# A change to a kernel

A Trainium2 kernel in raw Bass. Each change is traced through the code before it is run; then its result is given, and at the end why.

## The inputs

The reference program's inputs, by name, type and shape:

~~~text
x: float32 [1250, 768]
src: int32 [20000]
dst: int32 [20000]
L0_gnn_W1: float32 [768, 768]
L0_gnn_att_src1: float32 [768]
L0_gnn_att_dst1: float32 [768]
L0_gnn_b1: float32 [768]
L0_gnn_W2: float32 [768, 768]
L0_gnn_att_src2: float32 [768]
L0_gnn_att_dst2: float32 [768]
L0_gnn_b2: float32 [768]
L1_gnn_W1: float32 [768, 2048]
L1_gnn_a1_src: float32 [4, 512]
L1_gnn_a1_dst: float32 [4, 512]
L1_gnn_b1: float32 [2048]
L1_gnn_W2: float32 [2048, 768]
L1_gnn_a2_src: float32 [1, 768]
L1_gnn_a2_dst: float32 [1, 768]
L1_gnn_b2: float32 [768]
~~~

## The kernel

This version passes the check below. Parts that the changes do not touch are left out, as marked.

~~~python
import concourse.bass as bass
from concourse import mybir
from contextlib import ExitStack
N, E, D, HEADS, HID = 1250, 20000, 768, 4, 512
T = 125
NT = N // T
PAIRS = NT // 2
KD = D // 128
KH = HID // 128
HALF = D // 2
CP = 2 * T
CH = 4
EC = CH * T
NS = E // EC
NEG = -3.0e38
SLOPE = 0.2
EPS = 1e-5
AC = 2 * HEADS
HW0, HW1 = D + 2, HID + 2
NATT = 3 + HEADS
LAST = NATT - 1
def gnn(nc, x, src, dst, W1a, s1a, d1a, b1a, W2a, s2a, d2a, b2a, W1b, s1b, d1b, b1b, W2b, s2b, d2b, b2b, out):
    f32, f32r, bf16, f16 = mybir.dt.float32, mybir.dt.float32r, mybir.dt.bfloat16, mybir.dt.float16
    i32, u16 = mybir.dt.int32, mybir.dt.uint16
    ALU, ACT, AX = mybir.AluOpType, mybir.ActivationFunctionType, mybir.AxisListType
    ctx = ExitStack()
    with ctx:
        def sb(name, shape, dt):
            return ctx.enter_context(nc.sbuf_tensor(name, shape, dt))
        def sem(name):
            return ctx.enter_context(nc.semaphore(name))
        def pair(name):
            return [sem(name + "0"), sem(name + "1")]
        mask_dram = nc.dram_tensor("mask_dram", (N, N), bf16).ap()
        h2_dram = nc.dram_tensor("h2_dram", (N, D), f32).ap()
        x1_dram = nc.dram_tensor("x1_dram", (N, D), f32).ap()
        CT = sb("CT", [128, NT * N], u16)
# ... lines 38 to 40 left out
        nat = sb("nat", [128, 2, D], f32)
        hb = sb("hb", [128, 2 * NT * HW0], f32r)
        ring = sb("ring", [128, 2, D], f32)
        P = sb("P", [128, NT, CP], f32)
# ... lines 45 to 50 left out
        stage = sb("stage", [128, 2, D], f32)
# ... lines 52 to 55 left out
        wc_raw = sb("wc_raw", [128, KD * (2 + AC)], f32)
        acol = sb("acol", [128, 3, NT, 2 * HEADS], f32)
        mtile = sb("mtile", [128, 2], f32)
        started = sb("started", [128, 4], f32)
        wct = sb("wct", [128, 2], f32)
        M = sb("M", [128, NT], f32)
        asc = sb("asc", [128, 2, NT], f32)
        pc = sb("pc", [128, 4, 2], f32)
        col = sb("col", [128, 2, 6], f32)
        rstd = sb("rstd", [128, 2], f32)
        expo = sb("expo", [128, 1], f32)
        tab = sb("tab", [1, 3 * NT], i32)
        h0_hi = hb[:, 0:NT * HW0].rearrange("p (s f) -> p s f", f=HW0)
        h0_lo = hb[:, NT * HW0:2 * NT * HW0].rearrange("p (s f) -> p s f", f=HW0)
        h1_hi = hb[:, 0:NT * HW1].rearrange("p (s f) -> p s f", f=HW1)
        h1_lo = hb[:, NT * HW1:2 * NT * HW1].rearrange("p (s f) -> p s f", f=HW1)
        TAIL = 2 * NT * HW1
        WA, WB, WC = KD * (D + 2), KD * (HID + AC), KH * (D + 2)
        w0_hi = wb[:, 0:WA].rearrange("p (k f) -> p k f", f=D + 2)
# ... lines 75 to 81 left out
        iota = flatP[:, 0:625].bitcast(f16)
# ... lines 83 to 85 left out
        oh_dst = [flat_stage[:, 1250 + 63 * q:1250 + 63 * (q + 1)].bitcast(f16) for q in range(CH)] + [brow[:, 625:688].bitcast(f16)]
        zeros = flatP[:, 2001:2064].bitcast(f16)
        ecol = ring[:, 0, 0:2 * CH * NS].rearrange("p (q c) -> p q c", q=2 * CH)
        edge = ring[:, 1, 0:64]
        selfcol = ring[:, 1, 64:64 + NT]
        C = [arow[:, :], attv[:, :, :].rearrange("p n f -> p (n f)")[:, 0:N]]
# ... lines 92 to 95 left out
        ps_o = ctx.enter_context(nc.psum_tensor("ps_o", [128, 4, 512], f32))
        ps_h2 = ctx.enter_context(nc.psum_tensor("ps_h2", [128, 2, 512], f32))
        ps_t = ctx.enter_context(nc.psum_tensor("ps_t", [128, 512], f32))
        ps_a = ctx.enter_context(nc.psum_tensor("ps_a", [128, 512], f32))
        ps_c = ps_o[:, 0:3, :].rearrange("p b f -> p (b f)")
        ps_ct = [ps_h2[:, 0, :], ps_h2[:, 1, :], ps_t[:, :]]
        s_edges, s_x_const, s_conv, s_const = sem("s_edges"), sem("s_x_const"), sem("s_conv"), sem("s_const")
        s_etr, s_ecol, s_prep, s_tabps, s_tab = sem("s_etr"), sem("s_ecol"), sem("s_prep"), sem("s_tabps"), sem("s_tab")
        s_ltr, s_iota = sem("s_ltr"), sem("s_iota")
        s_oh, s_used, s_self, s_cdone = sem("s_oh"), sem("s_used"), sem("s_self"), sem("s_cdone")
        s_cev, s_mk, s_mst, s_ctr, s_ctev = sem("s_cev"), sem("s_mk"), pair("s_mst"), sem("s_ctr"), sem("s_ctev")
        s_wst, s_att, s_whi, s_wlo, s_wcol, s_wcs, s_hcol = (pair("s_wst"), sem("s_att"), sem("s_whi"), sem("s_wlo"), sem("s_wcol"),
                                                                 sem("s_wcs"), sem("s_hcol"))
        s_nat, s_tr, s_thi, s_tlo, s_tuse = pair("s_nat"), sem("s_tr"), sem("s_thi"), sem("s_tlo"), sem("s_tuse")
        s_oev, s_hhi, s_ones = sem("s_oev"), sem("s_hhi"), sem("s_ones")
        s_ml, s_mx, s_mcol = pair("s_ml"), sem("s_mx"), sem("s_mcol")
        s_diag, s_row, s_rev, s_as = sem("s_diag"), sem("s_row"), sem("s_rev"), sem("s_as")
        s_pc, s_pdiag, s_prow, s_prev = sem("s_pc"), sem("s_pdiag"), sem("s_prow"), sem("s_prev")
        s_arg, s_exp, s_p, s_phi, s_plo, s_agg = sem("s_arg"), sem("s_exp"), sem("s_p"), sem("s_phi"), sem("s_plo"), sem("s_agg")
# ... lines 115 to 117 left out
        s_sum, s_mean, s_sq, s_var, s_pow, s_fin, s_xst = (sem("s_sum"), sem("s_mean"), sem("s_sq"), sem("s_var"),
                                                           sem("s_pow"), sem("s_fin"), pair("s_xst"))
        FINAL = (1, LAST)
        def head(j): return j - 2 if 2 <= j < LAST else None
        def h_phase(j): return j not in FINAL
        def hw(j): return HID if head(j) is not None else D
        def ky(j): return KH if head(j) is not None else KD
        def tb(j): return 0 if j == 0 else 2 * NT + 2 * NT * head(j)
        def tg(j): return tb(j) + NT
        def ob(j): return {0: 0, 1: 2 * NT, LAST: 3 * NT + 2 * NT * HEADS}[j] if head(j) is None else 3 * NT + 2 * NT * head(j)
        def og(j): return ob(j) + (NT if h_phase(j) else 0)
        def ahead(j): return j > 2 and j != LAST
        def hh(j): return j * NT
        def h2b(j): return 0 if j == 0 else (1 + head(j)) * NT
        AS = {j: acol[0:T, min(j, 1) if j < 2 else (1 if j < LAST else 2), :, :] for j in range(NATT)}
        AS[0], AS[1] = acol[0:T, 0, :, 0:2], acol[0:T, 0, :, 2:4]
        AS[LAST] = acol[0:T, 2, :, 0:2]
        def as_of(j): return AS[j][:, :, 0 if head(j) is None else 2 * head(j)]
        def ad_of(j): return AS[j][:, :, 1 if head(j) is None else 2 * head(j) + 1]
        events = []
        def event(key, w, n, k0, c0, width, hi=None, lo=None, att=None, raw=None, ring=True):
            prev = events[-1] if events else None
            e = dict(key=key, w=w, n=n, k0=k0, c0=c0, width=width, hi=hi, lo=lo, att=att, raw=raw, ring=ring, prev=prev,
                     first=sum(e["n"] for e in events),
                     att_first=sum(1 for e in events if e["att"]),
                     col_first=sum(2 * e["n"] for e in events if e["att"]),
                     hi_first=sum(e["n"] for e in events if e["hi"] is not None),
                     own_first=sum(e["n"] for e in events if e["att"] and e["hi"] is not None),
                     slot_first=[sum(e["n"] // 2 if e["ring"] else e["n"] * (1 - q) for e in events) for q in range(2)])
            events.append(e)
        RAW1 = 2 * KD
        def att1(g):
            event("W1b_att%d" % g, W1b, KD, 0, HID * g, HID, att=(s1b, d1b, g), raw=lambda c: RAW1 + AC * c + 2 * g)
# ... lines 151 to 160 left out
        EV = {e["key"]: e for e in events}
        def done(key): return EV[key]["first"] + EV[key]["n"]
        AT = {("H", 0): ("W1b_att1", "W2a_att", "W1b_att2"), ("G", 0): (None, "W1b_att3", "W1b_att0"), ("G", 1): (None, "W1b0", None)}
# ... lines 164 to 167 left out
        def weights_at(chunk, phase, j, i, u, points=(0, 1, 2), halves=False):
            at = AT.get((phase, j))
            if isinstance(at, str):
                if 1 in points and (u == 1 or halves) and not (isinstance(i, int) and i == PAIRS - 1):
                    chunk(at, i, None, *((u,) if halves else ()))
            elif at:
                if not isinstance(i, int):
                    if 1 in points:
                        chunk(at[1], i - 1, u)
                elif at[0 if i == 0 else 2]:
                    for c in [3 * u + point for point in points]:
                        chunk(at[0 if i == 0 else 2], c // 2, c % 2)
        def number(ev, h, q):
            return 2 * h + q if ev["ring"] else h
        def w_free(key):
            if key == "W1a": return 0
            if key == "W2a": return NT
            if key == "W1b0": return 2 * NT
            g = int(key[3:])
            return 2 * NT + 2 * NT * g if key.startswith("W2b") else 2 * NT + 2 * NT * (g - 1) + NT
        BIAS = [b1a, b2a] + [b1b] * HEADS + [b2b]
        ROUNDS = [(0, 4), (4, 4), (8, 2)]
        NROW = len(ROUNDS)
        def rl_final(j): return 0 if j == 1 else HEADS * PAIRS
        def rl_head(j): return head(j) * PAIRS
        BACK = [stage[0:T, 0, :], stage[0:T, 1, :], attv[0:T, 0, :], attv[0:T, 1, :], nat[0:T, 0, :], nat[0:T, 1, :]]
        def back(t): return ring[0:T, t % 2, :] if t >= NT - 2 else BACK[t % len(BACK)]
        def back_loads(j, t): return (0 if j == 1 else 1 + (t % len(BACK) < NT - 2 - len(BACK))) + t // len(BACK) + 1
        EARLY = 3
        def hst(j): return 0 if j == 0 else (1 + head(j)) * PAIRS
        def pairs(eng, body, after_first=None, before_last=None):
            body(0)
            if after_first:
                after_first()
            with eng.Fori(1, PAIRS - 1, 1) as i:
                body(i)
            if before_last:
                before_last()
            body(PAIRS - 1)
        def rows(i, u): return bass.ds(i * CP + u * T, T)
        def tile_of(i, u): return bass.ds(2 * i + u, 1)
        block = ctx.enter_context(nc.Block())
        @block.sync
        def _(sp):
            sp.dma_start(dst_i, dst.rearrange("(c e) -> c e", e=EC)).then_inc(s_edges, 16)
            sp.dma_start(src_i, src.rearrange("(c e) -> c e", e=EC)).then_inc(s_edges, 16)
            def chunk(key, h, q):
                ev = EV[key]
                w, c = ev["width"], number(ev, h, q)
                if ev["att"] and isinstance(h, int) and c == 0:
                    vectors(ev)
                g = ev["first"] + c
                if not isinstance(h, int) or not ev["ring"] or (ev["prev"] and not ev["prev"]["ring"]):
                    sp.wait_ge(s_wlo, g)
                elif g >= 2:
                    sp.wait_ge(s_wlo, g - 1)
                rows_ = bass.ds(128 * (ev["k0"] + c), 128)
                sp.dma_start(stage[:, q or 0, 0:w], ev["w"][rows_, ev["c0"]:ev["c0"] + w]).then_inc(s_wst[q or 0], 16)
            def vectors(ev):
                va, vd, g = ev["att"]
                if ev["col_first"]:
                    sp.wait_ge(s_wcol, ev["col_first"])
                for n, v in enumerate((va, vd)):
                    row = v.rearrange("(a f) -> a f", a=1) if g is None else v[g:g + 1, :]
                    w = ev["width"]
                    sp.dma_start(attv[:, n, 0:w], row.broadcast_to([128, w])).then_inc(s_att, 16)
            def bias(j):
                if j:
                    sp.wait_ge(s_oev, og(j - 1) + NT)
                else:
                    sp.wait_ge(s_cdone, NT)
                w = hw(j)
                b = BIAS[j][w * head(j):w * (head(j) + 1)] if head(j) is not None else BIAS[j]
                sp.dma_start(brow[:, 0:w], b.rearrange("(a f) -> a f", a=1).broadcast_to([128, w])).then_inc(s_b, 16)
            def mask_load(j, i, u):
                if not (isinstance(i, int) and j == 0 and i == 0):
                    sp.wait_ge(s_mx, NT * j + 2 * i + u - 1)
                sp.dma_start(mask[0:T, u, :], mask_dram[rows(i, u), :]).then_inc(s_ml[u], 16)
# ... lines 246 to 253 left out
            def load_back(j, t):
                sp.wait_ge(s_hst[t % 2], 16 * (hst(j - 1) + t // 2 + 1))
                if t == 0:
                    sp.wait_ge(s_wlo, done("W1b_att0" if j == 1 else "W2b%d" % (HEADS - 1)))
                if t == 4:
                    sp.wait_ge(s_tr, 2 * (tg(j - 1) + NT))
                if t >= len(BACK):
                    sp.wait_ge(s_split, NT * (j == LAST) + t - len(BACK) + 1)
                sp.dma_start(back(t), h2_dram[T * t:T * (t + 1), :]).then_inc(s_back[t % len(BACK)], 16)
            def vectors_before_loop(phase, j):
                at = AT.get((phase, j))
                if at and not isinstance(at, str) and at[1] and EV[at[1]]["att"]:
                    vectors(EV[at[1]])
            for j in range(NATT):
                def in_h(i):
                    for u in range(2):
                        if ahead(j):
                            mask_load(j, i, u)
                    for u in range(2):
                        weights_at(chunk, "H", j, i, u)
                def in_g(i):
                    for u in range(2):
                        if not ahead(j) and not (isinstance(i, int) and i == PAIRS - 1):
                            mask_load(j, i + 1, u)
                    for u in range(2):
                        weights_at(chunk, "G", j, i, u)
# ... lines 280 to 295 left out
            for u in range(2):
                sp.wait_ge(s_hst[u], 16 * (1 + HEADS) * PAIRS)
                sp.wait_ge(s_xst[u], 16 * 2 * PAIRS)
        @block.gpsimd
        def _(pool):
# ... lines 301 to 310 left out
            g.iota(edge[:, 11:12], pattern=[[1, 1]], base=1, channel_multiplier=1, allow_small_or_imprecise_dtypes=True)
            pool.wait_ge(s_iota, 2)
            g.affine_select(out=ident[:, :], in_=ident[:, :], compare_op=ALU.not_equal, fill=1.0, base=0,
                            pattern=[[-1, 128]], channel_multiplier=1)
            g.affine_select(out=edge[0:NT, 20:30], in_=edge[0:NT, 20:30], compare_op=ALU.is_gt, fill=0.0, base=0,
                            pattern=[[1, NT]], channel_multiplier=-1).then_inc(s_const, 1)
            def load_tile(srcd, j, i, u):
                t = tb(j) + 2 * i + u
                if not (j == 0 and isinstance(i, int) and i == 0):
                    pool.wait_ge(s_tr, 2 * (t - 1))
                pool.dma_start(nat[0:T, u, :], srcd[rows(i, u), :]).then_inc(s_nat[u], 16)
            def h2_load(j, i, u):
                pool.wait_ge(s_hst[u], 16 * (hst(j) + i))
                pool.dma_start(ring[0:T, u, :], h2_dram[rows(i, u), :]).then_inc(s_rl[u], 16)
            def h2_store(j, i, u):
                pool.wait_ge(s_h2ev, h2b(j) + 2 * i + u + 1)
                pool.dma_start(h2_dram[rows(i, u), :], ring[0:T, u, :]).then_inc(s_hst[u], 16)
            for j in range(NATT):
                f = NT * (j == LAST)
                if h_phase(j):
                    if j == 2:
                        for u in range(2):
                            pool.wait_ge(s_xst[u], 16 * PAIRS)
                    pairs(pool, lambda i: [load_tile(x if j == 0 else x1_dram, j, i, u) for u in range(2)
                                           if not (ahead(j) and isinstance(i, int) and i == 0)])
                    more = head(j) is not None and head(j) > 0
                    if more:
                        for u in range(2):
                            h2_load(j, 0, u)
                    def step(i):
                        for u in range(2):
                            if isinstance(i, int) and i == PAIRS - 1 and ahead(j + 1):
                                load_tile(x1_dram, j + 1, 0, u)
                            h2_store(j, i, u)
                            if more and not (isinstance(i, int) and i == PAIRS - 1):
                                h2_load(j, i + 1, u)
                    pairs(pool, step)
                else:
                    def res_load(i, u):
                        if isinstance(i, int) and i == 0:
                            pool.wait_ge(s_split, f + NT)
                            pool.wait_ge(s_hst[u], 16 * (hst(j - 1) + PAIRS))
                        pool.dma_start(ring[0:T, u, :], (x if j == 1 else x1_dram)[rows(i, u), :]).then_inc(s_rl[u], 16)
                    for u in range(2):
                        res_load(0, u)
                    def finish(i):
                        for u in range(2):
                            n = f + 2 * i + u
                            pool.wait_ge(s_var, n + 1)
                            g.tensor_tensor(rstd[0:T, u:u + 1], col[0:T, u, 5:6], expo[0:T, :], ALU.pow).then_inc(s_pow, 1)
                            if not (isinstance(i, int) and i == PAIRS - 1):
                                res_load(i + 1, u)
                            pool.wait_ge(s_fin, n + 1)
                            pool.dma_start((x1_dram if j == 1 else out)[rows(i, u), :], nat[0:T, u, :]).then_inc(s_xst[u], 16)
                    pairs(pool, finish)
        @block.scalar
        def _(act):
            a = nc.scalar.activation
            def chunk(key, h, q):
                ev = EV[key]
                c = number(ev, h, q)
                if ev["hi"] is None:
                    return
                if isinstance(h, int) and c == 0:
                    free(key)
                act.wait_ge(s_wst[q or 0], 16 * (ev["slot_first"][q or 0] + h + 1))
                o = ev["hi"][:, c, 0:ev["width"]] if isinstance(h, int) else \
                    ev["hi"][:, bass.ds(c, 1), 0:ev["width"]].rearrange("p a f -> p (a f)")
                a(o, stage[:, q or 0, 0:ev["width"]], ACT.Copy).then_inc(s_whi, 1)
            def free(key):
                if w_free(key):
                    act.wait_ge(s_tuse, w_free(key))
                if key == "W2b0":
                    act.wait_ge(s_agg, 2 * NT)
            def free_before_loop(phase, j):
                at = AT.get((phase, j))
                if at and not isinstance(at, str) and at[1] and EV[at[1]]["hi"] is not None:
                    free(at[1])
            def transposed(t, u, K, func, rounds=(0, 1)):
                n = K // 2
                for r in rounds:
                    act.wait_ge(s_tr, 2 * t + r + 1)
                    if r == 0 and not (isinstance(t, int) and t < 2):
                        act.wait_ge(s_tuse, t - 1)
                    a(tr_hi[:, u, n * r:n * (r + 1), :], ps_t[:, 0:n * T].rearrange("p (k n) -> p k n", n=T), func)\
                        .then_inc(s_thi, 1)
            def h_tile(j, i, u):
                t = tb(j) + 2 * i + u
                w = hw(j)
                h = h0_hi if w == D else h1_hi
                act.wait_ge(s_tuse, t + 1)
                if w == D:
                    o = h[0:T, tile_of(i, u), 0:D].rearrange("p a (b f) -> p (a b) f", b=2)
                    a(o, ps_o[0:T, 2 * u:2 * u + 2, 0:HALF], ACT.Copy).then_inc(s_hhi, 1)
                else:
                    o = h[0:T, tile_of(i, u), 0:w].rearrange("p a (b f) -> p (a b) f", b=2)
                    a(o, ps_o[0:T, 2 * u:2 * u + 2, 0:w // 2], ACT.Copy).then_inc(s_hhi, 1)
            def row(j, k):
                rr = NROW * j + k
                t0, n = ROUNDS[k]
                act.wait_ge(s_row, rr + 1)
                a(arow[0:T, T * t0:T * (t0 + n)], ps_h2[0:T, rr % 2, 0:T * n], ACT.Copy).then_inc(s_rev, 1)
            def pair_row(j, i):
                act.wait_ge(s_prow, PAIRS * j + i + 1)
                if not (isinstance(i, int) and i == 0 and j == 0):
                    act.wait_ge(s_arg, NT * (PAIRS * j + i))
                a(prow[0:T, :, :], ps_a[0:T, 0:2 * CP].rearrange("p (a c) -> p a c", a=2), ACT.Copy).then_inc(s_prev, 1)
            def exps(j, i, half):
                for s in range(PAIRS * half, PAIRS * (half + 1)):
                    act.wait_ge(s_arg, NT * (PAIRS * j + i) + s + 1)
                    a(P[0:T, s, :], P[0:T, s, :], ACT.Exp, bias=asc[0:T, 1, s:s + 1]).then_inc(s_exp, 1)
            def p_high(j, i, u):
                p = NT * j + 2 * i + u
                act.wait_ge(s_p, NT * (PAIRS * j + i + 1))
                if not (isinstance(i, int) and i == 0 and j == 0):
                    act.wait_ge(s_agg, p - 1)
                a(p_hi[0:T, u, :, :], P[0:T, :, T * u:T * (u + 1)], ACT.Copy).then_inc(s_phi, 1)
            def split_high(j, tiles):
                for t in tiles:
                    if t == 0:
                        act.wait_ge(s_agg, NT * j)
                    if t < NT - 2:
                        act.wait_ge(s_back[t % len(BACK)], 16 * back_loads(j, t))
                    else:
                        act.wait_ge(s_h2ev, h2b(j - 1) + t + 1)
                    a(h0_hi[0:T, t, 0:D], back(t), ACT.Copy).then_inc(s_hhi, 1)
            def evac(j, i, u):
                n = NT * j + 2 * i + u
                if j in FINAL:
                    f = NT * (j == LAST) + 2 * i + u
                    act.wait_ge(s_mean, f + 1)
                    a(junk[0:T, :], nat[0:T, u, :], ACT.Square, bias=col[0:T, u, 3:4], accum_out=col[0:T, u, 4:5])\
                        .then_inc(s_sq, 1)
                elif head(j) is not None:
                    act.wait_ge(s_oev, og(j) + 2 * i + u + 1)
                    a(junk[0:T, 0:HID], nat[0:T, u, 0:HID], ACT.Exp).then_inc(s_eexp, 1)
            def aggregate(j):
                if not ahead(j):
# ... lines 449 to 457 left out
                def body(i):
                    peeled = isinstance(i, int)
                    more = not (peeled and i == PAIRS - 1)
                    for u, before in ((0, (i - 1, 1)), (1, (i, 0))):
                        has = not (peeled and i == 0 and u == 0)
                        tt = tg(j) + 2 * before[0] + before[1] if j not in FINAL and has else None
                        if j in FINAL:
                            if u == 0 and more:
                                pair_row(j, i + 1)
                            if has:
                                evac(j, *before)
                            if more:
                                exps(j, i + 1, u)
                            if u == 1 and more:
                                p_high(j, i + 1, 0)
                                p_high(j, i + 1, 1)
                            weights_at(chunk, "G", j, i, u)
                            continue
                        if has:
                            evac(j, *before)
                        if tt is not None:
# ... lines 479 to 484 left out
                            transposed(tt, before[1], ky(j), func, (1,))
                        weights_at(chunk, "G", j, i, u)
                        if u == 0 and more:
                            exps(j, i + 1, 0)
                        if u == 1 and more:
                            p_high(j, i + 1, 0)
                            p_high(j, i + 1, 1)
                pairs(act, body, lambda: free_before_loop("G", j))
                evac(j, PAIRS - 1, 1)
                if j not in FINAL:
                    transposed(tg(j) + NT - 1, 1, ky(j), func)
            def counts_out(t):
                for r, (t0, n) in enumerate(ROUNDS):
                    rr = 3 * t + r
                    act.wait_ge(s_ctr, rr + 1)
                    a(CT3[0:T, t0:t0 + n, T * t:T * (t + 1)],
                      ps_ct[r][0:T, 0:n * T].rearrange("p (n c) -> p n c", c=T), ACT.Copy).then_inc(s_ctev, 1)
            for c in range(KD):
                chunk("W1a", c // 2, c % 2)
            for t in range(NT):
                if t >= 2:
                    act.wait_ge(s_mk, t - 1)
                act.wait_ge(s_cdone, t + 1)
                a(C[t % 2][0:T, :], ps_c[0:T, 0:N], ACT.Copy).then_inc(s_cev, 1)
                if t:
# ... lines 510 to 547 left out
        def _(dve):
            v = nc.vector
            def chunk(key, h, q, half=None):
# ... lines 551 to 555 left out
                if ev["att"] and half != 1:
                    dve.wait_ge(s_att, 32 * (ev["att_first"] + 1))
                    for n in range(2):
# ... lines 559 to 566 left out
                        v.tensor_tensor_reduce(out=junk[:, 0:w], in0=stage[:, u, 0:w], in1=attv[:, n, 0:w], scale=1.0, scalar=0.0,
                                               op0=ALU.mult, op1=ALU.add, accum_out=wct[:, n:n + 1]).then_inc(s_wcol, 1)
                if half == 0:
                    return
                if ev["hi"] is not None:
                    dve.wait_ge(s_whi, ev["hi_first"] + c + 1)
                    ins = v.tensor_tensor(at(ev["lo"], 0, w), stage[:, u, 0:w], at(ev["hi"], 0, w).bitcast(f32), ALU.subtract)
# ... lines 574 to 579 left out
                        v.tensor_copy(at(ev["hi"], w, w + 2), wct[:, :]).then_inc(s_wcs, 1)
                        dve.wait_ge(s_wcs, ev["own_first"] + c + 1)
                        ins = v.tensor_tensor(at(ev["lo"], w, w + 2), wct[:, :], at(ev["hi"], w, w + 2).bitcast(f32), ALU.subtract)
                ins.then_inc(s_wlo, 1)
            def columns(hi, lo, w, raw, n, last, count):
                dve.wait_ge(s_wlo, done(last))
                r = wc_raw[:, raw:raw + KD * n].rearrange("p (k c) -> p k c", c=n)
                v.tensor_copy(hi[:, :, w:w + n], r).then_inc(s_hcol, 1)
                dve.wait_ge(s_hcol, count + 1)
                v.tensor_tensor(lo[:, :, w:w + n], r, hi[:, :, w:w + n].bitcast(f32), ALU.subtract).then_inc(s_hcol, 1)
            def low(t, u, K, relu, rounds=(0, 1)):
                n = K // 2
                for r in rounds:
                    dve.wait_ge(s_thi, 2 * t + r + 1)
                    o = tr_lo[:, u, n * r:n * (r + 1), :]
                    p = ps_t[:, 0:n * T].rearrange("p (k n) -> p k n", n=T)
                    h = tr_hi[:, u, n * r:n * (r + 1), :].bitcast(f32)
                    if relu:
                        v.scalar_tensor_tensor(out=o, in0=p, scalar=0.0, in1=h, op0=ALU.max, op1=ALU.subtract)\
                            .then_inc(s_tlo, 1)
                    else:
                        v.tensor_tensor(o, p, h, ALU.subtract).then_inc(s_tlo, 1)
            def h_low(j, i, u):
                w = hw(j)
                dve.wait_ge(s_hhi, hh(j) + 2 * i + u + 1)
                if w == D:
                    def v3(t): return t[0:T, tile_of(i, u), 0:D].rearrange("p a (b f) -> p (a b) f", b=2)
                    v.tensor_tensor(v3(h0_lo), ps_o[0:T, 2 * u:2 * u + 2, 0:HALF], v3(h0_hi).bitcast(f32),
                                    ALU.subtract).then_inc(s_oev, 1)
                else:
                    def v2(t): return t[0:T, tile_of(i, u), 0:w].rearrange("p a (b f) -> p (a b) f", b=2)
                    v.tensor_tensor(v2(h1_lo), ps_o[0:T, 2 * u:2 * u + 2, 0:w // 2], v2(h1_hi).bitcast(f32),
                                    ALU.subtract).then_inc(s_oev, 1)
            def a_cols(j, where, i, u):
                if where == "H":
                    to, c, p = AS[j], (2 if j == 0 else AC), ps_o[0:T, 2 * u + 1, hw(j) // 2:hw(j) // 2 + (2 if j == 0 else AC)]
                else:
                    to, c, p = AS[1 if j == 0 else LAST], 2, ps_h2[0:T, 1, HALF:HALF + 2]
                o = to[:, tile_of(i, u), 0:c].rearrange("p a c -> p (a c)")
                if where == "G" and head(j):
                    v.tensor_tensor(o, o, p, ALU.add)
                else:
                    v.tensor_copy(o, p)
            def diag(j, k):
                rr = NROW * j + k
                t0, n = ROUNDS[k]
                o = flatP[0:T, 500 * k:500 * k + n * T].rearrange("p (n c) -> p n c", c=T)
                if j and k == 0:
                    dve.wait_ge(s_plo, NT * j)
                v.tensor_tensor(o, ident[0:T, 0:T].unsqueeze(1).broadcast_to([T, n, T]),
                                as_of(j)[:, t0:t0 + n].unsqueeze(2).broadcast_to([T, n, T]), ALU.mult).then_inc(s_diag, 1)
            def scaled(j):
                if j:
                    dve.wait_ge(s_arg, NT * PAIRS * j)
                    dve.wait_ge(s_exp, NT * PAIRS * j)
                v.tensor_scalar(asc[0:T, 0, :], as_of(j), 1.0 - SLOPE, None, ALU.mult)
                v.tensor_scalar(asc[0:T, 1, :], as_of(j), SLOPE, None, ALU.mult).then_inc(s_as, 1)
            def maxes(j, i, u):
                n = NT * j + 2 * i + u
                if isinstance(i, int) and i == 0 and u == 0:
                    dve.wait_ge(s_rev, NROW * (j + 1))
                dve.wait_ge(s_ml[u], 16 * (PAIRS * j + i + 1))
                v.memset(started[0:T, u:u + 1], 0.0)
                v.tensor_tensor_reduce(out=mask[0:T, u, :], in0=arow[0:T, :], in1=mask[0:T, u, :],
                                       scale=1.0, scalar=NEG, op0=ALU.add, op1=ALU.max,
                                       accum_out=mtile[0:T, u:u + 1]).then_inc(s_mx, 1)
                if ahead(j):
                    dve.wait_ge(s_mx, n + 1)
                    v.tensor_copy(M[0:T, tile_of(i, u)], mtile[0:T, u:u + 1]).then_inc(s_mcol, 1)
# ... lines 649 to 666 left out
            def pair_diag(j, i):
                n = PAIRS * j + i
                dve.wait_ge(s_pc, 4 * n + 4)
                if isinstance(i, int) and i == 0:
                    dve.wait_ge(s_row, NROW * (j + 1))
                else:
                    dve.wait_ge(s_plo, NT * j + 2 * i)
                v.tensor_tensor(flatP[0:T, 0:2 * CP].rearrange("p (n c) -> p n c", c=T),
                                ident[0:T, 0:T].unsqueeze(1).broadcast_to([T, 4, T]),
                                pc[0:T, 2:4, :].rearrange("p a c -> p (a c)").unsqueeze(2).broadcast_to([T, 4, T]), ALU.mult)\
                    .then_inc(s_pdiag, 1)
            def args(j, i, half):
                if half == 0:
                    if isinstance(i, int) and i == 0:
                        dve.wait_ge(s_as, j + 1)
                    dve.wait_ge(s_prev, PAIRS * j + i + 1)
                for s in range(PAIRS * half, PAIRS * (half + 1)):
                    v.scalar_tensor_tensor(out=P[0:T, s, :], in0=prow[0:T, 0, :], scalar=asc[0:T, 0, s:s + 1],
                                           in1=prow[0:T, 1, :], op0=ALU.add, op1=ALU.max).then_inc(s_arg, 1)
            def counts(j, i, half):
                for s in range(PAIRS * half, PAIRS * (half + 1)):
                    dve.wait_ge(s_exp, NT * (PAIRS * j + i) + s + 1)
                    v.scalar_tensor_tensor(out=P[0:T, s, :], in0=P[0:T, s, :], scalar=1.0,
                                           in1=CT3[0:T, s, bass.ds(i * CP, CP)], op0=ALU.min, op1=ALU.mult).then_inc(s_p, 1)
            def p_low(j, i, u):
                p = NT * j + 2 * i + u
                dve.wait_ge(s_phi, p + 1)
                v.tensor_tensor(p_lo[0:T, u, :, :], P[0:T, :, T * u:T * (u + 1)], p_hi[0:T, u, :, :].bitcast(f32),
                                ALU.subtract).then_inc(s_plo, 1)
            def norm(j, i, u):
# ... lines 697 to 699 left out
                if j >= 2:
                    v.tensor_scalar(col[0:T, u, 0:1], ps_o[0:T, 2 * u + 1, w:w + 1], 1e-16, None, ALU.add).then_inc(s_den, 1)
                    dve.wait_ge(s_den, n - 2 * NT + 1)
                    v.reciprocal(col[0:T, u, 1:2], col[0:T, u, 0:1]).then_inc(s_rd, 1)
                else:
                    v.reciprocal(col[0:T, u, 1:2], ps_o[0:T, 2 * u + 1, w:w + 1]).then_inc(s_rd, 1)
                dve.wait_ge(s_rd, n + 1)
                if isinstance(i, int) and i == 0 and u == 0:
                    dve.wait_ge(s_b, 16 * (j + 1))
                if j in FINAL and not (isinstance(i, int) and i == 0 and j == 1):
                    if not (isinstance(i, int) and i == 0):
                        dve.wait_ge(s_xst[u], 16 * (PAIRS * (j == LAST) + i))
                v3 = lambda t: t.rearrange("p (b f) -> p b f", b=2)
                v.scalar_tensor_tensor(out=v3(nat[0:T, u, 0:2 * w]), in0=ps_o[0:T, 2 * u:2 * u + 2, 0:w], scalar=col[0:T, u, 1:2],
                                       in1=v3(brow[0:T, 0:2 * w]), op0=ALU.mult, op1=ALU.add).then_inc(s_oev, 1)
            def split_low(j, tiles):
                if j in FINAL:
                    for t in tiles:
                        dve.wait_ge(s_hhi, hh(j) + t + 1)
                        v.tensor_tensor(h0_lo[0:T, t, 0:D], back(t), h0_hi[0:T, t, 0:D].bitcast(f32), ALU.subtract).then_inc(s_split, 1)
            def stage1(j, i, u):
                norm(j, i, u)
                if j in FINAL:
                    f = NT * (j == LAST) + 2 * i + u
                    dve.wait_ge(s_oev, og(j) + 2 * i + u + 1)
                    dve.wait_ge(s_rl[u], 16 * (rl_final(j) + i + 1))
                    v.scalar_tensor_tensor(out=nat[0:T, u, :], in0=nat[0:T, u, :], scalar=1.0, in1=ring[0:T, u, :],
                                           op0=ALU.mult, op1=ALU.add, accum_out=col[0:T, u, 2:3]).then_inc(s_sum, 1)
                    dve.wait_ge(s_sum, f + 1)
                    v.tensor_scalar(col[0:T, u, 3:4], col[0:T, u, 2:3], -1.0 / D, None, ALU.mult).then_inc(s_mean, 1)
            def stage2(j, i, u):
                if j in FINAL:
                    f = NT * (j == LAST) + 2 * i + u
                    dve.wait_ge(s_sq, f + 1)
                    v.tensor_scalar(col[0:T, u, 5:6], col[0:T, u, 4:5], 1.0 / D, EPS, ALU.mult, ALU.add).then_inc(s_var, 1)
                elif head(j) is not None:
                    e = NT * (j - 2) + 2 * i + u
                    dve.wait_ge(s_eexp, e + 1)
                    v.tensor_scalar(junk[0:T, 0:HID], junk[0:T, 0:HID], 1.0, -1.0, ALU.min, ALU.add).then_inc(s_emin, 1)
                    dve.wait_ge(s_emin, e + 1)
                    v.scalar_tensor_tensor(out=nat[0:T, u, 0:HID], in0=nat[0:T, u, 0:HID], scalar=0.0, in1=junk[0:T, 0:HID],
                                           op0=ALU.max, op1=ALU.add).then_inc(s_y, 1)
            def stage3(j, i, u, rounds=(0, 1)):
                if j not in FINAL:
                    low(tg(j) + 2 * i + u, u, ky(j), j == 0, rounds)
            def stage4(j, i, u):
                if j in FINAL:
                    f = NT * (j == LAST) + 2 * i + u
                    dve.wait_ge(s_pow, f + 1)
                    v.tensor_scalar(nat[0:T, u, :], nat[0:T, u, :], col[0:T, u, 3:4], rstd[0:T, u:u + 1], ALU.add, ALU.mult)\
                        .then_inc(s_fin, 1)
                    return
                t = tg(j) + 2 * i + u
                dve.wait_ge(s_tuse, t + 1)
                a_cols(j, "G", i, u)
                if head(j):
                    dve.wait_ge(s_rl[u], 16 * (rl_head(j) + i + 1))
                    r3 = ring[0:T, u, :].rearrange("p (b f) -> p b f", b=2)
                    v.tensor_tensor(r3, r3, ps_h2[0:T, :, 0:HALF], ALU.add).then_inc(s_h2ev, 1)
                else:
                    if not (isinstance(i, int) and i == 0 and j == 0):
                        dve.wait_ge(s_hst[u], 16 * (hst(j) + i))
                    v.tensor_copy(ring[0:T, u, :].rearrange("p (b f) -> p b f", b=2), ps_h2[0:T, :, 0:HALF])\
                        .then_inc(s_h2ev, 1)
# ... lines 764 to 862 left out
            v.tensor_reduce(out=edge[0:NS, 12:13], in_=dst_f, axis=AX.X, op=ALU.min)
            v.tensor_reduce(out=edge[0:NS, 13:14], in_=dst_f, axis=AX.X, op=ALU.max).then_inc(s_prep, 1)
            dve.wait_ge(s_prep, 1)
            dve.wait_ge(s_const, 1)
            ed = lambda a, b, p=NS: edge[0:p, a:b]
            v.tensor_scalar(ed(30, 40), ed(0, NT), ed(13, 14), None, ALU.is_le)
            v.tensor_scalar(ed(40, 50), ed(0, NT), float(T - 1), ed(12, 13), ALU.add, ALU.is_ge).then_inc(s_prep, 1)
            dve.wait_ge(s_prep, 2)
            v.tensor_tensor(ed(30, 40), ed(30, 40), ed(40, 50), ALU.mult).then_inc(s_prep, 1)
            dve.wait_ge(s_prep, 3)
            v.tensor_scalar(ed(40, 50), ed(30, 40), ed(10, 11), None, ALU.mult)
            v.tensor_scalar(ed(50, 60), ed(30, 40), ed(11, 12), None, ALU.mult).then_inc(s_prep, 1)
            dve.wait_ge(s_etr, 1)
            v.tensor_copy(ecol[0:T], ps_t[0:T, 0:2 * CH * NS].rearrange("p (q c) -> p q c", q=2 * CH)).then_inc(s_ecol, 1)
            dve.wait_ge(s_ltr, 1)
            ps_lim = ps_a
            v.tensor_reduce(out=ed(14, 15, NT), in_=ps_lim[0:NT, 0:NS], axis=AX.X, op=ALU.min)
            v.tensor_reduce(out=ed(15, 16, NT), in_=ps_lim[0:NT, NS:2 * NS], axis=AX.X, op=ALU.max).then_inc(s_prep, 1)
            dve.wait_ge(s_prep, 5)
            v.tensor_scalar(ed(14, 15, NT), ed(14, 15, NT), float(NS), float(NS - 1), ALU.add, ALU.min).then_inc(s_prep, 1)
            dve.wait_ge(s_prep, 6)
            v.scalar_tensor_tensor(out=ed(15, 16, NT), in0=ed(14, 15, NT), scalar=1.0, in1=ed(15, 16, NT), op0=ALU.add, op1=ALU.max)\
# ... lines 885 to 892 left out
            v.scalar_tensor_tensor(out=tab[0:1, 2 * NT:3 * NT], in0=edge[0:1, 20:30], scalar=float(NS), in1=edge[0:1, 30:40],
                                   op0=ALU.add, op1=ALU.subtract).then_inc(s_tab, 1)
            for c in range(KD):
                chunk("W1a", c // 2, c % 2)
            v.memset(h0_hi[0:T, :, D:D + 2].bitcast(f32), 1.0)
            v.memset(h0_lo[0:T, :, D:D + 2].bitcast(f32), 0.0).then_inc(s_ones, 1)
            dve.wait_ge(s_tab, 1)
            def from_counts(t):
                dve.wait_ge(s_cev, t + 1)
                if t >= 2:
                    dve.wait_ge(s_mst[t % 2], 16 * (t // 2))
                v.tensor_scalar(mask[0:T, t % 2, :], C[t % 2][0:T, :], 0.5, NEG, ALU.is_lt, ALU.mult).then_inc(s_mk, 1)
            dve.wait_ge(s_ecol, 1)
            for t in range(NT):
                lo = dve.value_load(tab[0:1, t:t + 1], min_val=0, max_val=NS - 1)
                hi = dve.value_load(tab[0:1, NT + t:NT + t + 1], min_val=1, max_val=NS)
                sh = dve.value_load(tab[0:1, 2 * NT + t:2 * NT + t + 1], min_val=1, max_val=NS * NT)
                with dve.Fori(lo, hi, 1) as c:
                    for q in range(CH):
                        dve.wait_ge(s_used, CH * (c + sh) + q + 1)
                        v.tensor_scalar(oh_dst[q][0:T, 0:T], iota[0:T, T * t:T * (t + 1)], ecol[0:T, q, bass.ds(c, 1)], None, ALU.is_equal)
                        v.tensor_scalar(oh_src[q][0:T, :], iota[0:T, :], ecol[0:T, CH + q, bass.ds(c, 1)], None, ALU.is_equal)\
                            .then_inc(s_oh, 1)
                if t:
                    dve.wait_ge(s_cdone, t)
                v.tensor_scalar(oh_dst[CH][0:T, 0:T], iota[0:T, T * t:T * (t + 1)], selfcol[0:T, t:t + 1], None, ALU.is_equal)
                v.tensor_scalar(oh_src[CH][0:T, :], iota[0:T, :], selfcol[0:T, t:t + 1], None, ALU.is_equal).then_inc(s_self, 1)
                if t:
                    from_counts(t - 1)
            from_counts(NT - 1)
# ... lines 923 to 977 left out
        def _(pe):
            mm = nc.tensor.matmul
            def transposes(t, u, K, ready, r):
                n = K // 2
                if r == 0:
                    ready()
                if not (isinstance(t, int) and t == 0 and r == 0):
                    pe.wait_ge(s_tlo, 2 * t + r)
                else:
                    pe.wait_ge(s_ctev, 3 * NT)
                for k in range(n):
                    kk = n * r + k
                    ins = nc.tensor.transpose(ps_t[:, T * k:T * (k + 1)], nat[0:T, u, 128 * kk:128 * (kk + 1)], ident[0:T, 0:T])
                ins.then_inc(s_tr, 1)
            def product(o, K, u, w_hi, w_lo, parts, between={}):
                for k in range(K):
                    for a_, b_, st, sp_ in ((tr_hi, w_hi, k == 0, False), (tr_hi, w_lo, False, False), (tr_lo, w_hi, False, k == K - 1)):
                        for b, (c0, c1) in enumerate(parts):
                            ins = mm(o[:, b, 0:c1 - c0], a_[:, u, k, :], b_[:, k, c0:c1], start=st, stop=sp_)
                    if k in between:
                        between[k]()
                    if k == K - 1:
                        ins.then_inc(s_tuse, 1)
# ... lines 1001 to 1029 left out
            def pair_row(j, i):
                n = PAIRS * j + i
                pe.wait_ge(s_pdiag, n + 1)
                if not (isinstance(i, int) and i == 0 and j == 0):
                    pe.wait_ge(s_prev, n)
                mm(ps_a[0:T, 0:2 * CP], ones[0:T, :], flatP[0:T, 0:2 * CP], start=True, stop=True).then_inc(s_prow, 1)
            def y_ready(j, i, u):
                def f():
                    if head(j) is None:
                        pe.wait_ge(s_oev, og(j) + 2 * i + u + 1)
                    else:
                        pe.wait_ge(s_y, NT * head(j) + 2 * i + u + 1)
                return f
# ... lines 1043 to 1063 left out
            nc.tensor.transpose(ps_a[0:NT, 0:NS], edge[0:NS, 40:50], ident[0:NS, 0:NS])
            nc.tensor.transpose(ps_a[0:NT, NS:2 * NS], edge[0:NS, 50:60], ident[0:NS, 0:NS]).then_inc(s_ltr, 1)
            pe.wait_ge(s_prep, 8)
            mm(ps_a[0:1, 160:170], edge[0:NT, 14:15], ident[0:NT, 0:NT], start=True, stop=True)
            mm(ps_a[0:1, 170:180], edge[0:NT, 15:16], ident[0:NT, 0:NT], start=True, stop=True)
            mm(ps_a[0:1, 192:202], edge[0:NT, 16:17], edge[0:NT, 20:30], start=True, stop=True).then_inc(s_tabps, 1)
            pe.wait_ge(s_tab, 1)
            BANKS = ((0, 512), (512, 1024), (1024, N))
            def transpose_counts(t):
                pe.wait_ge(s_cev, t + 1)
                for r, (t0, n) in enumerate(ROUNDS):
                    if t:
                        pe.wait_ge(s_ctev, 3 * t + r - 2)
                    for q in range(n):
                        ins = nc.tensor.transpose(ps_ct[r][0:T, T * q:T * (q + 1)], C[t % 2][0:T, T * (t0 + q):T * (t0 + q + 1)],
                                                  ident[0:T, 0:T])
                    ins.then_inc(s_ctr, 1)
            for t in range(NT):
                lo = pe.value_load(tab[0:1, t:t + 1], min_val=0, max_val=NS - 1)
                hi = pe.value_load(tab[0:1, NT + t:NT + t + 1], min_val=1, max_val=NS)
                sh = pe.value_load(tab[0:1, 2 * NT + t:2 * NT + t + 1], min_val=1, max_val=NS * NT)
                if t:
                    pe.wait_ge(s_cev, t)
                for b, (c0, c1) in enumerate(BANKS):
                    mm(ps_o[0:T, b, 0:c1 - c0], zeros[0:T, 0:T], iota[0:T, c0:c1], start=True, stop=False)
                with pe.Fori(lo, hi, 1) as c:
                    for q in range(CH):
                        pe.wait_ge(s_oh, CH * (c + sh) + q + 1)
                        for b, (c0, c1) in enumerate(BANKS):
                            ins = mm(ps_o[0:T, b, 0:c1 - c0], oh_dst[q][0:T, 0:T], oh_src[q][0:T, c0:c1], start=False, stop=False)
                        ins.then_inc(s_used, 1)
                pe.wait_ge(s_self, t + 1)
                for b, (c0, c1) in enumerate(BANKS):
                    ins = mm(ps_o[0:T, b, 0:c1 - c0], oh_dst[CH][0:T, 0:T], oh_src[CH][0:T, c0:c1], start=False, stop=True)
                ins.then_inc(s_cdone, 1)
                if t:
                    transpose_counts(t - 1)
            transpose_counts(NT - 1)
            pe.wait_ge(s_ecol, 1)
            for j in range(NATT):
                if h_phase(j):
# ... lines 1105 to 1108 left out
                    def nat_ready(i, u):
                        return lambda: pe.wait_ge(s_nat[u], 16 * (n_nat + i + 1))
# ... lines 1111 to 1138 left out
                    def body(i):
                        h_tile(i, 0)
                        h_tile(i, 1)
# ... lines 1142 to 1149 left out
                else:
                    for k in range(3):
                        row(j, k)
                    pair_row(j, 0)
                pe.wait_ge(s_ones, {0: 1, 1: 1, LAST: 3}.get(j, 2))
                def body(i):
                    peeled = isinstance(i, int)
# ... lines 1157 to 1171 left out
                    def last_tile(r):
                        return lambda: transposes(tg(j) + NT - 1, 1, ky(j), y_ready(j, PAIRS - 1, 1), r)
                    next_h(j, PAIRS - 1, 0, {1 if j == 0 else 2: last_tile(0), 3: last_tile(1)})
                    next_h(j, PAIRS - 1, 1)
_INS = ["x", "src", "dst",
        "L0_gnn_W1", "L0_gnn_att_src1", "L0_gnn_att_dst1", "L0_gnn_b1", "L0_gnn_W2", "L0_gnn_att_src2", "L0_gnn_att_dst2", "L0_gnn_b2",
        "L1_gnn_W1", "L1_gnn_a1_src", "L1_gnn_a1_dst", "L1_gnn_b1", "L1_gnn_W2", "L1_gnn_a2_src", "L1_gnn_a2_dst", "L1_gnn_b2"]
def kernel(**inputs):
# ... lines 1180 to 1185 left out
    for name in _INS:
        a = np.ascontiguousarray(inputs[name])
        arrays["in_" + name] = a
        args.append(nc.dram_tensor("in_" + name, a.shape, mb.dt.from_np(a.dtype), kind="ExternalInput").ap())
    args.append(nc.dram_tensor("out_0", (N, D), mb.dt.float32, kind="ExternalOutput").ap())
# ... lines 1191 to 1194 left out
~~~

## The check

Each version is built for the chip and then run in the instruction-level simulator with its race detector on. The run must end, and the outputs must be finite and agree with the reference within bounds. A version can fail by a data race, a semaphore race, a deadlock, NaN or inf, wrong values, a read of memory that it has not written, or a refusal by the build. The simulator fills memory that was never written with NaN and refuses most reads of bytes that still belong to an earlier tile. The race detector takes semaphore waits and drains, with what follows from them, as order. Queue order serves between TensorE's matmuls and transposes, except in the row-tile case below; on another engine it does not order a compute instruction's write after an earlier compute instruction's read, whatever the distance. It also counts as data races, when nothing orders them, two engines on one PSUM bank and 32-partition quadrant, reads included; two matmuls from different row tiles of one tiling mode into one bank and quadrant; and two Pool instructions in which different Q7 cores both read or both write the same 16 partitions, the cores being counted from each operand's start partition. A wait on an engine's compute instruction covers its earlier compute instructions. Most reads of SBUF or PSUM bytes last written under another tensor's name are refused, padding included.

## Change 1, to the kernel above

~~~diff
--- before.py
+++ after.py
@@ -102,7 +102,7 @@
         s_edges, s_x_const, s_conv, s_const = sem("s_edges"), sem("s_x_const"), sem("s_conv"), sem("s_const")
         s_etr, s_ecol, s_prep, s_tabps, s_tab = sem("s_etr"), sem("s_ecol"), sem("s_prep"), sem("s_tabps"), sem("s_tab")
         s_ltr, s_iota = sem("s_ltr"), sem("s_iota")
-        s_oh, s_used, s_self, s_cdone = sem("s_oh"), sem("s_used"), sem("s_self"), sem("s_cdone")
+        s_oh, s_ohd, s_used, s_self, s_cdone = sem("s_oh"), sem("s_ohd"), sem("s_used"), sem("s_self"), sem("s_cdone")
         s_cev, s_mk, s_mst, s_ctr, s_ctev = sem("s_cev"), sem("s_mk"), pair("s_mst"), sem("s_ctr"), sem("s_ctev")
         s_wst, s_att, s_whi, s_wlo, s_wcol, s_wcs, s_hcol = (pair("s_wst"), sem("s_att"), sem("s_whi"), sem("s_wlo"), sem("s_wcol"),
                                                                  sem("s_wcs"), sem("s_hcol"))
@@ -317,7 +317,8 @@
             def load_tile(srcd, j, i, u):
                 t = tb(j) + 2 * i + u
                 if not (j == 0 and isinstance(i, int) and i == 0):
-                    pool.wait_ge(s_tr, 2 * (t - 1))
+                    if not (j == 2 and isinstance(i, int) and i == 0):
+                        pool.wait_ge(s_tr, 2 * (t - 1))
                 pool.dma_start(nat[0:T, u, :], srcd[rows(i, u), :]).then_inc(s_nat[u], 16)
             def h2_load(j, i, u):
                 pool.wait_ge(s_hst[u], 16 * (hst(j) + i))
@@ -325,14 +326,25 @@
             def h2_store(j, i, u):
                 pool.wait_ge(s_h2ev, h2b(j) + 2 * i + u + 1)
                 pool.dma_start(h2_dram[rows(i, u), :], ring[0:T, u, :]).then_inc(s_hst[u], 16)
+            for u in range(2):
+                load_tile(x, 0, 0, u)
+            pool.sem_inc(s_ohd, CH * NS)
+            pool.wait_ge(s_tab, 1)
+            pool.wait_ge(s_ecol, 1)
+            for t in range(NT):
+                lo = pool.value_load(tab[0:1, t:t + 1], min_val=0, max_val=NS - 1)
+                hi = pool.value_load(tab[0:1, NT + t:NT + t + 1], min_val=1, max_val=NS)
+                sh = pool.value_load(tab[0:1, 2 * NT + t:2 * NT + t + 1], min_val=1, max_val=NS * NT)
+                with pool.Fori(lo, hi, 1) as c:
+                    for q in range(CH):
+                        pool.wait_ge(s_used, CH * (c + sh) + q + 1)
+                        g.tensor_scalar(oh_dst[q][0:T, 0:T], iota[0:T, T * t:T * (t + 1)], ecol[0:T, q, bass.ds(c, 1)], None,
+                                        ALU.is_equal).then_inc(s_ohd, 1)
             for j in range(NATT):
                 f = NT * (j == LAST)
                 if h_phase(j):
-                    if j == 2:
-                        for u in range(2):
-                            pool.wait_ge(s_xst[u], 16 * PAIRS)
                     pairs(pool, lambda i: [load_tile(x if j == 0 else x1_dram, j, i, u) for u in range(2)
-                                           if not (ahead(j) and isinstance(i, int) and i == 0)])
+                                           if not (isinstance(i, int) and i == 0)])
                     more = head(j) is not None and head(j) > 0
                     if more:
                         for u in range(2):
@@ -358,11 +370,19 @@
                             n = f + 2 * i + u
                             pool.wait_ge(s_var, n + 1)
                             g.tensor_tensor(rstd[0:T, u:u + 1], col[0:T, u, 5:6], expo[0:T, :], ALU.pow).then_inc(s_pow, 1)
-                            if not (isinstance(i, int) and i == PAIRS - 1):
+                            last = isinstance(i, int) and i == PAIRS - 1
+                            if not last:
                                 res_load(i + 1, u)
+                            elif j == 1 and u == 1:
+                                next_block(0)
                             pool.wait_ge(s_fin, n + 1)
                             pool.dma_start((x1_dram if j == 1 else out)[rows(i, u), :], nat[0:T, u, :]).then_inc(s_xst[u], 16)
+                    def next_block(u):
+                        pool.wait_ge(s_xst[u], 16 * PAIRS)
+                        load_tile(x1_dram, 2, 0, u)
                     pairs(pool, finish)
+                    if j == 1:
+                        next_block(1)
         @block.scalar
         def _(act):
             a = nc.scalar.activation
@@ -910,7 +930,6 @@
                 with dve.Fori(lo, hi, 1) as c:
                     for q in range(CH):
                         dve.wait_ge(s_used, CH * (c + sh) + q + 1)
-                        v.tensor_scalar(oh_dst[q][0:T, 0:T], iota[0:T, T * t:T * (t + 1)], ecol[0:T, q, bass.ds(c, 1)], None, ALU.is_equal)
                         v.tensor_scalar(oh_src[q][0:T, :], iota[0:T, :], ecol[0:T, CH + q, bass.ds(c, 1)], None, ALU.is_equal)\
                             .then_inc(s_oh, 1)
                 if t:
@@ -1088,6 +1107,7 @@
                     mm(ps_o[0:T, b, 0:c1 - c0], zeros[0:T, 0:T], iota[0:T, c0:c1], start=True, stop=False)
                 with pe.Fori(lo, hi, 1) as c:
                     for q in range(CH):
+                        pe.wait_ge(s_ohd, CH * (c + sh) + q + 1)
                         pe.wait_ge(s_oh, CH * (c + sh) + q + 1)
                         for b, (c0, c1) in enumerate(BANKS):
                             ins = mm(ps_o[0:T, b, 0:c1 - c0], oh_dst[q][0:T, 0:T], oh_src[q][0:T, c0:c1], start=False, stop=False)
~~~

### Trace

**1. Hunks in order.**
- A semaphore `s_ohd` is added.
- `load_tile` drops its `s_tr` wait for `j == 2`, peeled `i == 0` (buffer `nat`).
- Pool gains the two first `x` loads, `pool.sem_inc(s_ohd, CH * NS)`, waits on `s_tab` and `s_ecol`, then NT dynamic loops writing `oh_dst[q]` with a Pool `tensor_scalar`. These read `iota` (in `flatP`), `ecol` (in `ring`) and `tab`.
- The `s_xst` waits before the `j == 2` loads go, and all peeled `i == 0` loads leave the `pairs` call.
- `finish` calls `next_block(0)` before the last store, and `next_block(1)` runs after the phase.
- DVE loses its `oh_dst[q]` write.
- PE gains a wait on `s_ohd`.

**2. Does the count of `s_ohd` agree with PE's wait?** The table row is built with `scalar=float(NS), in1=edge[0:1, 30:40], op0=ALU.add, op1=ALU.subtract`. So `sh` is a running total plus NS minus `lo`, and `c + sh` is NS plus the global round r. NS = 20000/500 = 40 and CH*NS = 160.
- In round 0, q = 0, PE waits for 161, which is the seed of 160 plus one Pool write.
- In round 0, q = 3, it waits for 164, the fourth write.
- In round 50, q = 2, it waits for 160+200+3 = 363, the 203rd write.
- In the last round R-1, q = 3, it waits for 160+4R, all of them.

Only Pool increments `s_ohd`, so the count closes.

**3. Can the Pool loop deadlock?** Pool waits `s_used >= CH*(c+sh)+q+1`, the same line DVE uses. The round 0, q = 0 wait is 161. It is met by the seed that also releases DVE, whose line is in the omitted part. Round 1 waits for 165 and up, which PE's round 0 supplies. The two `x` loads before it wait for nothing, since `j == 0`, `i == 0` skips the `s_tr` wait. `s_tab` and `s_ecol` come from DVE without Pool's loop. The later `load_tile` trips with i >= 1 need `s_tr` from H tiles, which come after the counts anyway. No cycle appears.

**4. Is the Pool `tensor_scalar` legal?** Output and `iota` are fp16 in SBUF, and the scalar is a `[T, 1]` column of `ecol`. No PSUM operand appears, and the Trainium skill's GPSIMD page bars Pool from PSUM. All operands start at partition 0, so each core k keeps its own 16 partitions on every instruction.

**5. Which bytes does `oh_dst[q]` occupy, and who else owns them at the start?** The line is `flat_stage[:, 1250 + 63 * q:1250 + 63 * (q + 1)]` for q = 0..3. By its name and extent `flat_stage` is the flattened `stage` of 2*768 = 1536 floats; its defining line is left out. Floats 1250..1501 are therefore slot 1, columns 482..733.

The first weights pass through the same bytes. SP runs `sp.dma_start(stage[:, q or 0, 0:w], ...)` for W1a. ACT reads `stage[:, q or 0, 0:ev["width"]]` in `chunk("W1a", c // 2, c % 2)`, and DVE reads `stage[:, u, 0:w]` in its chunk. `w0_hi` has rows of D+2, so w = 768. The odd chunks 1, 3 and 5 cover columns 482..733 of slot 1.

**6. How was the old `oh_dst` write kept after those reads?** The old write stood on DVE after `for c in range(KD): chunk("W1a", ...)`. In each chunk DVE waits on `s_wst`-dependent ACT work (`dve.wait_ge(s_whi, ...)`), so the DMA and ACT's read come first. DVE's own reads are followed in the chunk by `dve.wait_ge(s_wcs, ev["own_first"] + c + 1)`, which covers the earlier subtract. That order belonged to DVE's stream.

**7. Does any wait on Pool replace it?** Pool waits `pool.wait_ge(s_tab, 1)`. The increment is `.then_inc(s_tab, 1)` on the third `tab` row, and the next printed DVE lines are `for c in range(KD): chunk("W1a", ...)`. So `s_tab` reaches 1 before any DVE chunk of W1a has run. `s_ecol` is raised earlier still, at the copy from `ps_t`.

The remaining wait is `s_used >= 161..164` in round 0. Could its seed come after W1a?
- PE's printed loop raises `s_used` only after a matmul that itself waits on `s_oh`, so the seed is elsewhere.
- On PE an omitted place before `s_ltr` cannot wait for W1a, because DVE needs `s_ltr` before its chunks.
- On DVE nothing between the chunks and the loop seeds it.
- Whether SP could seed it is not shown. No printed line makes the seed follow `s_wlo`.

**8. First trips by hand.** DVE finishes `tab` and starts W1a chunk 0. Pool, released by `s_tab`, loads lo/hi/sh and writes `oh_dst[0]` into slot 1, columns 482..544, then slots up to column 733. Chunk 1 of W1a sits in that slot for ACT's `hi` copy and DVE's subtract, or its DMA is still landing. Chunks 3 and 5 are loaded over the one-hots afterwards, since SP waits only on `s_wlo`. Round 0 on Pool is thus unordered with SP's DMA writes and with the DVE reads. The one-hots could be lost, or W1a corrupted, but the unordered accesses come first.

**9. Remaining places.** `next_block(0)` waits `s_xst[0] >= 80`. The fifth u = 0 store was issued just before, so this is reachable, and it orders both the `x1_dram` rows and the `nat` slot 0 reuse. `next_block(1)` does the same for slot 1. Every earlier `nat` reader, those of j = 0 included, lies before the store, so the dropped `s_tr` wait closes there. Loads for i >= 1 follow both waits. The `i == 0` tiles are loaded once each: j = 0 at the start, j = 2 in `next_block`, and j > 2 in `step`.

**10. Forecast.** The counts, the deadlock question and the `nat` prefetch close. The Pool one-hot writes into `stage` are released by `s_tab`, which precedes the W1a staging on DVE, and nothing printed orders them with the DMA writes and the reads by ACT and DVE. A data race on `stage` slot 1 is expected first. The one doubt is the omitted seed of `s_used`.

Verdict before the run: it fails with a data race (chance of passing: 8 in 100).

### Result

The version failed with a data race.

~~~text
RaceCondition: Single-core race (core 0)
WRITE(stage) without proper synchronization with prior op READ(stage) which is Activation instruction #2, but this WRITE is only synchronized with Activation instructions through #0.
Prior Instruction I-2153 : ACT Activation wait:S[s_wst1]>=16 out=[dt.float32r@wb_set+770:[[9320, 128], [1, 768]]] in=[dt.float32@stage_set+768:[[1536, 128], [1, 768]], 0, 1, 0] func=ActivationFunctionType.Copy  update:S[s_whi]++1
Current Instruction I-807 :  PL TensorScalarPtr out=[dt.float16@stage_set+2500:[[3072, 125], [1, 125]]] in=[dt.float16@P_set:[[5000, 125], [1, 125]], dt.float32@ring_set:R[Pool_tmp_810][[1536, 125], [1, 1]]] op0=AluOpType.is_equal reverse0=False op1=AluOpType.bypass reverse1=False apply_transpose=False is_tensor_scalar_addr=False is_scalar_tensor_tensor=False is_tensor_tensor_scan=False negate_second_output=False  update:S[s_ohd]++1
~~~

## Trying a fix

Steps 5 to 8 found it: prior I-2153 is W1a chunk 1's Activation copy reading stage slot 1 (offset 768); I-807 is Pool's `oh_dst[0]` write at fp16 offset 2500, float 1250. Pool needs `s_wlo` at `done("W1a")`, which covers staging DMAs and both readers.

~~~diff
--- before.py
+++ after.py
@@ -332,4 +332,5 @@
             pool.wait_ge(s_tab, 1)
             pool.wait_ge(s_ecol, 1)
+            pool.wait_ge(s_wlo, done("W1a"))
             for t in range(NT):
                 lo = pool.value_load(tab[0:1, t:t + 1], min_val=0, max_val=NS - 1)
~~~

The last W1a increment of `s_wlo` follows every DVE subtract, each of which waited on `s_whi`, and ACT's copies waited on `s_wst`. One wait before the loop therefore covers all slot 1 chunks. The W1a chunks need nothing from Pool's loop, so no cycle appears. PE waits on every `s_ohd` count, so later users of `stage`, `ring` and `flatP` follow through PE. The remaining doubt is an omitted user or the seed of `s_used`. Chance of passing: 88 in 100.

The patched version passed the check.

The run confirms that one wait on `s_wlo` orders Pool's one-hot writes after the W1a staging; the patched version was not run on a chip. The patch cures the fault and keeps the Pool loop and the `nat` prefetch. It gives up the overlap of Pool's first one-hots with the W1a chunks. The left-out seed of `s_used` remains unseen, and no hunk was tested alone. The try also rests on left-out lines for the W1a event, whose `done` is 6 by its KD chunks, and for some of the waits of later users of `stage`, `ring` and `flatP`.

## Why change 1 failed

The rule is in the Trainium skill's overview page: engines run in parallel and meet only through semaphores. Before the change, DVE's own `s_whi` waits in six chunks stood before the write.

A chip would likely be harmed (not run). Pool may corrupt chunk 1 before ACT or DVE reads it. Chunk 3's load, which waits `s_wlo` of 2, would likely land on the round 0 one-hots before PE reads them.

The trace in hindsight. The forecast was right. Step 7 decided it: no Pool wait stood for `s_whi`. Recounted, NS 40, the seed 160, waits 161, 164 and 363, columns 482..733 and 80 for `s_xst` hold. Step 6's `s_wcs` cover for DVE's own read rested on partly left-out lines, as did the `s_used` seed in step 7. The first result settles that the seed does not order Pool after ACT's chunk 1. The patched version keeps the Pool loop, the early `x` loads and the `next_block` prefetch and passes, which agrees with steps 2, 3 and 9.

To carry over. When a write into a reused buffer moves to another engine, list the waits the old engine passed before it, and check that the new engine's own waits, with what follows from them, cover every earlier reader and writer of those bytes.
